# A change to a kernel

A Trainium2 kernel in raw Bass. Each change is traced through the code before it is run; then its result is given, and at the end why.

## The inputs

From the reference program:

~~~python
kernel_name = 'mk_prb_d4_jaxref_r8_b79cc8'
~~~

The reference program's inputs, by name, type and shape:

~~~text
L0_attn_x: float32 [16, 256, 128]
L0_attn_Wq: float32 [128, 128]
L0_attn_bq: float32 [128]
L0_attn_Wk: float32 [128, 128]
L0_attn_bk: float32 [128]
L0_attn_Wv: float32 [128, 128]
L0_attn_bv: float32 [128]
L0_attn_Wp: float32 [128, 128]
L0_attn_bp: float32 [128]
L0_ffn_kernel: bfloat16 [128, 128]
L0_ffn_input_scale: float32 [1]
L0_ffn_kernel_scale: float32 [1]
L0_ffn_bias: bfloat16 [128]
L1_attn_Wq: float32 [128, 128]
L1_attn_Wk: float32 [128, 128]
L1_attn_Wv: float32 [128, 128]
L1_attn_Wo: float32 [128, 128]
L1_attn_norm_w: float32 [16]
L1_ffn_U1: float32 [128, 32]
L1_ffn_V1: float32 [32, 512]
L1_ffn_b1: float32 [512]
L1_ffn_U2: float32 [512, 32]
L1_ffn_V2: float32 [32, 128]
L1_ffn_b2: float32 [128]
L2_attn_Wq: float32 [512, 128]
L2_attn_Wk: float32 [512, 128]
L2_attn_Wv: float32 [1024, 128]
L2_ffn_Wq: float32 [128, 128]
L2_ffn_routers: float32 [255, 128]
L2_ffn_leaf_keys: float32 [256, 128]
L2_ffn_leaf_values: float32 [256, 128]
L2_ffn_Wout_w: float32 [128, 128]
L2_ffn_Wout_b: float32 [128]
L3_attn_ln_g: float32 [128]
L3_attn_ln_b: float32 [128]
L3_attn_in_proj_w: float32 [512, 128]
L3_attn_conv_w: float32 [256, 4]
L3_attn_conv_b: float32 [256]
L3_attn_x_proj_w: float32 [40, 256]
L3_attn_dt_proj_w: float32 [256, 8]
L3_attn_dt_proj_b: float32 [256]
L3_attn_A_log: float32 [256, 16]
L3_attn_D: float32 [256]
L3_attn_out_proj_w: float32 [128, 256]
L3_attn_res_scale: float32 []
L3_ffn_Wqkv: float32 [6, 128, 3072]
L3_ffn_q_scale: float32 [6, 64]
L3_ffn_k_scale: float32 [6, 64]
L3_ffn_Wo: float32 [6, 1024, 128]
L3_ffn_ln_g: float32 [6, 128]
L3_ffn_ln_b: float32 [6, 128]
L3_ffn_W1: float32 [6, 128, 682]
L3_ffn_b1: float32 [6, 682]
L3_ffn_W2: float32 [6, 341, 128]
L3_ffn_b2: float32 [6, 128]
~~~

## The kernel

This version passes the check below. Parts that the changes do not touch are left out, as marked.

~~~python
import numpy as np
import concourse.bass as bass
from concourse import mybir
from contextlib import ExitStack
F32 = mybir.dt.float32
BF16 = mybir.dt.bfloat16
I32 = mybir.dt.int32
ALU = mybir.AluOpType
ACT = mybir.ActivationFunctionType
AX = mybir.AxisListType
P = 128
NSEQ, SEQ = 16, 256
TILES = SEQ // P
NT = NSEQ * TILES
EPS = 1e-5
NEG = -1e30
EXP_LN = "natural_log_exp_and_others"
class Stage:
# ... lines 19 to 22 left out
    def step(self, eng, name, fn, after=(), prev=(), dmas=0, dma="load", solo=False):
        assert name not in self.names, name
        self.names.add(name)
        self.steps.append((eng, name, fn, tuple(after), tuple(prev), dmas, dma, solo))
    def order(self, eng, names):
        place = {n: k for k, n in enumerate(names)}
        mine = sorted((s for s in self.steps if s[0] == eng), key=lambda s: place[s[1]])
        self.steps = mine + [s for s in self.steps if s[0] != eng]
# ... lines 31 to 36 left out
        for eng, name, _, _, _, dmas, dma, _ in steps:
# ... lines 38 to 56 left out
    def _write(self, steps, mark, count, turn, at):
        seen = {}
        for eng, name, fn, after, prev, dmas, dma, solo in steps:
# ... lines 60 to 70 left out
            for key, v in need.items():
# ... lines 72 to 75 left out
                e.wait_ge(self.sem(key), v if turn is None else turn * n + (v + n))
                waited = True
            if waited and solo and turn is not None:
# ... lines 79 to 89 left out
class Kernel:
    def __init__(self, nc, d, out, stages):
        self.nc, self.d, self.out, self.stages = nc, d, out, stages
    def sb(self, name, shape, dt=F32):
        return self.ctx.enter_context(self.nc.sbuf_tensor(f"{self.tag}_{name}", shape, dt))
# ... lines 95 to 107 left out
            self.ident = self.sb("ident", [P, P])
            self.identb = self.sb("identb", [P, P], BF16)
# ... lines 110 to 125 left out
    def layernorm(self, s, src, dst, name, after, prev=(), wprev=()):
# ... lines 127 to 141 left out
    def L0(self):
        nc, d, PS, X = self.nc, self.d, self.PS, self.X
        H, HD = 16, 8
        G = 4
# ... lines 146 to 153 left out
        sc = self.sb("sc", [P, 2])
# ... lines 155 to 159 left out
        qz = [self.sb(f"qz_{n}", [P, SEQ]) for n in ("p", "m", "r", "w")]
        def quantise(s, name, src, dst, w, scal, after, prev=(), first=None):
            xs, mg, r, t2 = (q[:, 0:w] for q in qz)
# ... lines 163 to 194 left out
        xq = self.sb("xq", [P, SEQ], BF16)
        yb = self.sb("yb", [P, TILES, P], BF16)
        qT = self.sb("qT", [P, SEQ])
        kT = self.sb("kT", [P, SEQ])
        qm = self.sb("qm", [P, H, SEQ])
        sm = self.sb("sm", [P, 2, G * SEQ])
        pT = self.sb("pT", [P, 2, G * SEQ])
        mx = self.sb("mx", [P, 2, G])
        ob = self.sb("ob", [P, TILES, H, HD])
        rl = self.sb("rl", [P, TILES, H])
        oT = self.sb("oT", [P, SEQ])
# ... lines 206 to 211 left out
        for n, (w, to, b) in enumerate((("q", qT, 0), ("k", kT, 1))):
# ... lines 213 to 231 left out
        def scores(u, qt, g):
            n = P * (qt + 1)
            def go(i):
                for h in range(G):
                    o = bank(u, qt)[:, h * n:h * n + n]
                    nc.tensor.matmul(o, qm[:, g * G + h, qt * P:qt * P + P], kT[:, 0:n], start=True, stop=False)
                    mm = nc.tensor.matmul(o[:, n - P:n], self.identb[:, :], cmaskb[:, :], start=False, stop=True)
                return mm
            s.step("pe", f"s_pe{u}", go, after=["k", f"qm{g * G + G - 1}"] + ([f"s_sub{u - 2}"] if u >= 2 else []) + ["q", "k"])
        def softmax(u, qt):
            n = P * (qt + 1)
            a = u % 2
            src = view(bank(u, qt), qt)
# ... lines 245 to 252 left out
        def turn(u, qt):
            n = P * (qt + 1)
            a = u % 2
            def go(i):
                for h in range(G):
                    for k in range(qt + 1):
                        c = h * (qt + 1) + k
                        mm = nc.tensor.transpose(PS[:, 4 + c // 4, (c % 4) * P:(c % 4 + 1) * P],
                                                 sm[:, a, h * n + k * P:h * n + k * P + P], self.ident[:, :])
                return mm
            s.step("pe", f"t_pe{u}", go, after=[f"s_exp{u}"] + ([f"t{u - 1}"] if u else ["v1", "xnT"]))
            s.step("act", f"t{u}", lambda i: nc.scalar.activation(
                pT[:, a, 0:G * n], PS[:, 4:6, :].rearrange("p b k -> p (b k)")[:, 0:G * n], ACT.Copy),
                after=[f"t_pe{u}"] + ([f"o_pe{u - 2}"] if u >= 2 else []), prev=[f"o_pe{len(units) - 2 + a}"])
        def output(u, qt, g):
            def go(i):
                for h in range(G):
                    hh = g * G + h
                    for k in range(qt + 1):
                        c = h * (qt + 1) + k
                        mm = nc.tensor.matmul(PS[:, 6 + qt, hh * (HD + 1):(hh + 1) * (HD + 1)], pT[:, u % 2, c * P:c * P + P],
# ... lines 274 to 284 left out
        last = len(units) - 1
# ... lines 286 to 308 left out
    def L1(self):
        nc, d, PS, X = self.nc, self.d, self.PS, self.X
        H, HD = 8, 16
# ... lines 312 to 338 left out
        kT = self.sb("kT", [P, SEQ])
# ... lines 340 to 346 left out
        oT = self.sb("oT", [P, SEQ])
# ... lines 348 to 356 left out
        for n, (w, to) in enumerate((("q", qT), ("k", kT))):
# ... lines 358 to 380 left out
        def out(i):
            for t in range(TILES):
                for h in range(H):
                    o = PS[:, 6 + t, h * (HD + 1):(h + 1) * (HD + 1)]
                    if t == 0:
                        mm = nc.tensor.matmul(o, sT[:, h, 0, :], vaug[:, 0, h, :], start=True, stop=True)
                    else:
                        nc.tensor.matmul(o, sT[:, h, 1, :], vaug[:, 0, h, :], start=True, stop=False)
                        mm = nc.tensor.matmul(o, sT[:, h, 2, :], vaug[:, 1, h, :], start=False, stop=True)
# ... lines 390 to 431 left out
        def back(i):
            for t in range(TILES):
                nc.tensor.matmul(PS[:, 5, t * P:t * P + P], oT[:, t * P:t * P + P], wt[:, 3, :], start=True, stop=True)
            for t in range(TILES):
                mm = nc.tensor.matmul(PS[:, 5, SEQ + t * P:SEQ + t * P + P], qr[:, t * P:t * P + P], v2[:, :], start=True, stop=True)
# ... lines 437 to 442 left out
    def L2(self):
        nc, d, PS, X = self.nc, self.d, self.PS, self.X
        H, R = 8, 64
        G = 4
        PAIRS = H // 2
        LEAVES, DEPTH = 256, 8
# ... lines 449 to 454 left out
        wo = self.sb("wo", [P, P])
        bo = self.sb("bo", [P, P])
        qz = self.sb("qz", [P, H, SEQ])
# ... lines 458 to 468 left out
        kT = self.sb("kT", [P, PAIRS, SEQ])
        v = self.sb("v", [P, TILES, H * P])
        sm = self.sb("sm", [P, 2, G, SEQ])
        pn = self.sb("pn", [P, 2, G, SEQ])
        pT = self.sb("pT", [P, 2, G * SEQ])
        mx = self.sb("mx", [P, 2, G])
        sl = self.sb("sl", [P, 2, G])
# ... lines 476 to 512 left out
        def scores(u, qt, g):
            def go(i):
                for h in range(G):
                    hh = g * G + h
                    mm = nc.tensor.matmul(bank(u)[:, h, :], qz[:, hh, qt * P:qt * P + P], kT[:, hh // 2, :], start=True, stop=True)
# ... lines 518 to 534 left out
        def turn(u):
            a = u % 2
            def go(i):
                for c in range(2 * G):
                    mm = nc.tensor.transpose(PS[:, 4 + c // 4, (c % 4) * P:(c % 4 + 1) * P],
                                             pn[:, a, c // 2, (c % 2) * P:(c % 2) * P + P], self.ident[:, :])
                return mm
            s.step("pe", f"t_pe{u}", go, after=[f"s_mul{u}"] + ([f"t{u - 1}"] if u else ["v0", "fqT", "ge"]))
            s.step("act", f"t{u}", lambda i: nc.scalar.activation(pT[:, a, :], PS[:, 4:6, :].rearrange("p b k -> p (b k)"), ACT.Copy),
                   after=[f"t_pe{u}"] + ([f"o_pe{u - 2}"] if u >= 2 else []), prev=[f"o_pe{2 + a}"])
        def output(u, qt, g):
            def go(i):
                for c in range(2 * G):
                    hh, k = g * G + c // 2, c % 2
                    mm = nc.tensor.matmul(PS[:, 6 + qt, 0:P], pT[:, u % 2, c * P:c * P + P], v[:, k, hh * P:(hh + 1) * P],
# ... lines 550 to 552 left out
        def gate():
# ... lines 554 to 561 left out
            for lev in range(DEPTH):
                n = 2 ** lev
                src = lp[lev % 2][:, :, 0:n]
# ... lines 565 to 590 left out
        s.step("pe", "w_pe", lambda i: [nc.tensor.matmul(PS[:, 6 + t, 0:P], rT[:, t * P:t * P + P], wo[:, :], start=False, stop=True) for t in range(TILES)][-1],
               after=["rT"])
        s.step("dve", "x1", lambda i: nc.vector.tensor_tensor(xs[:, :, :], xs[:, :, :], bo[:, :].unsqueeze(1).broadcast_to((P, TILES, P)), ALU.add), after=["ln_out1"])
        s.step("dve", "x_out", lambda i: nc.vector.tensor_tensor(seq_tiles(X, i), xs[:, :, :], PS[:, 6:8, 0:P], ALU.add), after=["x1", "w_pe"])
        s.run(NSEQ, table=EXP_LN)
    def L3a(self):
        nc, d, PS, X, Z = self.nc, self.d, self.PS, self.X, self.Z
        CH, NS, TAPS, DR = 2, 16, 4, 8
        G = 4
        UN = NS // G
# ... lines 601 to 606 left out
        wo = self.sb("wo", [P, CH, P])
# ... lines 608 to 620 left out
        s.step("sp", "in", lambda i: [
# ... lines 622 to 624 left out
            nc.sync.dma_start(wd[0:DR, :], d[pre + "dt_proj_w_T"]), nc.sync.dma_start(wo[:, :, :], d[pre + "out_proj_w_T"]),
# ... lines 626 to 628 left out
            after=["z0"], dmas=12)
        s.step("act", "ea", lambda i: nc.scalar.activation(na[:, :, :], al[:, :, :], ACT.Exp), after=["in"])
# ... lines 631 to 651 left out
        s.step("dve", "xs", lambda i: nc.vector.tensor_scalar(xs[:, :, :], seq_tiles(X, i), 1.0, None, ALU.mult), prev=["x_out"])
        self.layernorm(s, xs, xn, "ln", ["xs"], wprev=["lm_out1", "z_pe", "x1"])
        s.step("pe", "z_pe", lambda i: [nc.tensor.transpose(PS[:, 5, SEQ + t * P:SEQ + t * P + P], xn[:, t, :], self.ident[:, :]) for t in range(TILES)][-1],
               after=["ln_out1"], prev=["x_out"])
        def z_put(i):
            for r, c in ((slice(0, P // 2), 0), (slice(P // 2, P), 1)):
                op = nc.vector.tensor_scalar(Z[r, bass.ds(i, 1), c:c + SEQ], PS[r, 5, SEQ:2 * SEQ].unsqueeze(1), 1.0, None, ALU.mult)
# ... lines 659 to 661 left out
        s.step("pe", "xmT_pe", lambda i: [nc.tensor.transpose(PS[:, 4, t * P:t * P + P], xm[:, t, :], self.ident[:, :]) for t in range(TILES)][-1],
               after=["lm_out1"], prev=["dv1", "xmT"])
        s.step("act", "xmT", lambda i: nc.scalar.activation(xmT[:, :], PS[:, 4, 0:SEQ], ACT.Identity, bias=lg[:, 1:2], scale=lg[:, 0:1]),
# ... lines 665 to 668 left out
        s.step("act", "xp", lambda i: nc.scalar.activation(xp[:, :, PAD:PAD + SEQ], PS[:, 0, :].rearrange("p (c n) -> p c n", c=CH), ACT.Copy),
               after=["in_pe0"], prev=[f"cv{PAD}1"])
        s.step("act", "ze", lambda i: nc.scalar.activation(zg[:, :, :], PS[:, 1, :].rearrange("p (c n) -> p c n", c=CH), ACT.Exp, scale=-1.0),
               after=["in_pe1"], prev=["z_s"])
        for c in range(CH):
            s.step("dve", f"cv0{c}", lambda i, c=c: nc.vector.tensor_scalar(xc[:, c, :], xp[:, c, 0:SEQ], cw[:, c, 0:1], cb[:, c:c + 1], ALU.mult, ALU.add),
                   after=["xp"], prev=["y1%d" % c, "xd_pe"])
        for k in range(1, TAPS):
            for c in range(CH):
                s.step("dve", f"cv{k}{c}", lambda i, c=c, k=k: nc.vector.scalar_tensor_tensor(
                    xc[:, c, :], xp[:, c, k:k + SEQ], cw[:, c, k:k + 1], xc[:, c, :], ALU.mult, ALU.add), after=[f"cv{k - 1}{c}"])
        s.step("act", "xe", lambda i: nc.scalar.activation(xg[:, :, :], xc[:, :, :], ACT.Exp, scale=-1.0), after=[f"cv{PAD}0", f"cv{PAD}1"], prev=["x_s"])
        s.step("dve", "z_1", lambda i: nc.vector.tensor_scalar(zg[:, :, :], zg[:, :, :], 1.0, None, ALU.add), after=["ze"])
        s.step("dve", "z_r", lambda i: nc.vector.reciprocal(zg[:, :, :], zg[:, :, :]), after=["z_1"])
        s.step("dve", "z_s", lambda i: nc.vector.tensor_tensor(zs[:, :, :], zg[:, :, :], PS[:, 1, :].rearrange("p (c n) -> p c n", c=CH), ALU.mult),
               after=["z_r"], prev=["y2"])
        s.step("dve", "x_1", lambda i: nc.vector.tensor_scalar(xg[:, :, :], xg[:, :, :], 1.0, None, ALU.add), after=["xe"])
        s.step("dve", "x_r", lambda i: nc.vector.reciprocal(xg[:, :, :], xg[:, :, :]), after=["x_1"])
# ... lines 687 to 689 left out
        s.step("act", "xd", lambda i: nc.scalar.activation(xd[0:DR + 2 * NS, :], PS[0:DR + 2 * NS, 5, 0:SEQ], ACT.Copy), after=["xd_pe"],
# ... lines 691 to 693 left out
        for c in range(CH):
            s.step("dve", f"dv{c}", lambda i, c=c: nc.vector.tensor_scalar(dv[:, c, :], PS[:, 4, c * SEQ:(c + 1) * SEQ], db[:, c:c + 1], None, ALU.add),
# ... lines 696 to 698 left out
        s.step("act", "de", lambda i: nc.scalar.activation(de[:, :, :], de[:, :, :], ACT.Exp, scale=-1.0), after=["da"])
        s.step("act", "dl", lambda i: nc.scalar.activation(de[:, :, :], de[:, :, :], ACT.Ln, bias=1.0), after=["de"])
        s.step("dve", "dt", lambda i: nc.vector.scalar_tensor_tensor(dt[:, :, :], dv[:, :, :], 0.0, de[:, :, :], ALU.max, ALU.add),
               after=["dl"], prev=["dx", f"dA{UN - 1}"])
        s.step("dve", "dx", lambda i: nc.vector.tensor_tensor(dx[:, :, :], dt[:, :, :], xc[:, :, :], ALU.mult), after=["dt"], prev=[f"dbx{UN - 1}1"])
        def spread(u, first, b0):
            def go(i):
                for g in range(G):
                    r = first + u * G + g
                    mm = nc.tensor.matmul(PS[:, b0 + g // 2, (g % 2) * SEQ:(g % 2 + 1) * SEQ], self.ident[:, r:r + 1].broadcast_to((P, P)), xd[:, :],
                                          start=True, stop=True)
                return mm
            return go
        def sum_states(u):
            def go(i):
                for c in range(CH):
                    for g in range(G):
                        mm = nc.tensor.matmul(PS[:, 6 + c, 0:SEQ], self.ident[:, :], hc[:, c, g, :], start=(u == 0 and g == 0), stop=(u == UN - 1 and g == G - 1))
                return mm
            s.step("pe", f"y_pe{u}", go, after=[f"hc{u}0", f"hc{u}1"], prev=["y10", "y11"] if u == 0 else [])
        for u in range(UN):
            s.step("pe", f"b_pe{u}", spread(u, DR, 0), after=["xd"] + ([f"dbx{u - 1}0", f"dbx{u - 1}1"] if u else ["xp", "z_s"]))
            s.step("pe", f"c_pe{u}", spread(u, DR + NS, 2), after=["xd"] + ([f"hc{u - 1}0", f"hc{u - 1}1"] if u else []), prev=[] if u else [f"hc{UN - 1}1"])
            if u:
                sum_states(u - 1)
            def decay(i, u=u):
                for c in range(CH):
                    for g in range(G):
                        k = u * G + g
                        op = nc.scalar.activation(dA[:, c, g, 1:SEQ], dt[:, c, 1:SEQ], ACT.Exp, scale=na[:, c, k:k + 1])
                return op
            s.step("act", f"dA{u}", decay, after=["dt"] + ([f"h{u - 1}0", f"h{u - 1}1"] if u else []), prev=[] if u else [f"h{UN - 1}1"])
            for c in range(CH):
                s.step("dve", f"dbx{u}{c}", lambda i, c=c: nc.vector.tensor_tensor(
                    db_x[:, c, :, :], dx[:, c, :].unsqueeze(1).broadcast_to((P, G, SEQ)),
                    PS[:, 0:2, :].rearrange("p b (g n) -> p (b g) n", g=2), ALU.mult),
                    after=["dx", f"b_pe{u}"] + ([f"h{u - 1}{c}"] if u else []), prev=[] if u else [f"h{UN - 1}{c}"])
            for c in range(CH):
                s.step("dve", f"h{u}{c}", lambda i, c=c: nc.vector.tensor_tensor_scan(
                    flat(hs[:, c, :, :]), flat(dA[:, c, :, :]), flat(db_x[:, c, :, :]), 0.0, ALU.mult, ALU.add),
# ... lines 739 to 744 left out
        for c in range(CH):
            s.step("dve", f"y1{c}", lambda i, c=c: nc.vector.scalar_tensor_tensor(
                yT[:, c, :], xc[:, c, :], dd[:, c:c + 1], PS[:, 6 + c, 0:SEQ], ALU.mult, ALU.add), after=[f"y_pe{UN - 1}"], prev=["o_pe"])
        s.step("dve", "y2", lambda i: nc.vector.tensor_tensor(yT[:, :, :], yT[:, :, :], zs[:, :, :], ALU.mult), after=["y10", "y11"])
        s.step("pe", "o_pe", lambda i: [nc.tensor.matmul(PS[:, 5, t * P:t * P + P], yT[:, c, t * P:t * P + P], wo[:, c, :], start=(c == 0), stop=(c == CH - 1))
                                        for t in range(TILES) for c in range(CH)][-1], after=["y2", "xd"])
        s.step("dve", "x1", lambda i: nc.vector.tensor_tensor(xs[:, :, :], xs[:, :, :], xn[:, :, :], ALU.add), after=["lm_out1"])
        s.step("dve", "x_out", lambda i: nc.vector.scalar_tensor_tensor(
            seq_tiles(X, i).rearrange("p t d -> p (t d)"), PS[:, 5, 0:SEQ], res[:, :], xs[:, :, :].rearrange("p t d -> p (t d)"), ALU.mult, ALU.add),
            after=["x1", "o_pe"])
        s.run(NSEQ, table=EXP_LN)
    def L3f(self):
        nc, d, PS, X, Z = self.nc, self.d, self.PS, self.X, self.Z
        DEPTH, H, HD, WIN = 6, 16, 64, 32
        INNER = H * HD
        KEYS = 2 * WIN
        PAIRS = H // 2
        NW = P // WIN
        DI = int(P * 4 * 2 / 3)
        CHK = [(0, P), (P, P), (2 * P, DI - 2 * P)]
        QK_SCALE = 8.0
# ... lines 766 to 772 stand in the diff
        b2 = self.sb("b2", [P, 1])
        gb = self.sb("gb", [P, 2])
# ... lines 775 to 811 stand in the diff
        gg = self.sb("gg", [P, 3, GRP])
        hh = self.sb("hh", [P, 3, GRP])
        def at(name, l):
            a = d[pre + name][bass.ds(l, 1)]
            return a
        with nc.Fori(0, DEPTH) as l:
# ... lines 818 to 824 stand in the diff
                       nc.sync.dma_start(gb[:, 1:2], at("ln_b", l).rearrange("a (p b) -> (a p) b", b=1))]
                for c, (o, m) in enumerate(CHK):
                    out.append(nc.sync.dma_start(w2[0:m, c, :], at("W2", l)[:, o:o + m, :].rearrange("a p n -> (a p) n")))
                    for half in range(2):
                        out.append(nc.sync.dma_start(b1[0:m, half, c:c + 1], at("b1", l)[:, half * DI + o:half * DI + o + m].rearrange("a (p b) -> (a p) b", b=1)))
                for n, w in enumerate(("q_scale", "k_scale")):
                    out.append(nc.sync.dma_start(qks[:, 2 * n, :], at(w, l).broadcast_to((P, HD))))
                    for half in range(2):
# ... lines 833 to 839 stand in the diff
            s = self.stage()
            s.step("dve", "zc", lambda i: nc.vector.tensor_scalar(zc[:, :].unsqueeze(1), Z[:, bass.ds(i + 1, 1), 0:SEQ], 1.0, None, ALU.mult), prev=["p_pe1_5"])
            def front(t):
                for j in range(6):
                    n = 6 * t + j
                    b = n % 3
                    last = (n - 3) % 12
                    freed = [f"raw{last // 6}_{last % 6}"]
                    if j < 4:
                        w = wqkv[:, j * 512:(j + 1) * 512]
                    else:
                        w = wqkv[:, 2 * INNER:].rearrange("p (a h e) -> p h a e", h=2, e=HD)[:, j - 4, :, :]
                    s.step("pe", f"p_pe{t}_{j}", lambda i, b=b, w=w, t=t: nc.tensor.matmul(PS[:, b, :], zc[:, t * P:t * P + P], w, start=True, stop=True),
# ... lines 853 to 878 stand in the diff
                            to = slice(half * HD // 2, (half + 1) * HD // 2)
                            fr = slice((1 - half) * HD // 2, (2 - half) * HD // 2)
# ... lines 881 to 932 stand in the diff
                        out = []
                        for half in range(2):
                            for k in range(NW):
                                dst = vw[half * HD + part:half * HD + part + WIN, k + shift:k + shift + NW * (TILES - 1) + 1:NW, :]
                                out.append(nc.sync.dma_start(dst, v2[k * WIN:(k + 1) * WIN, :, half, :]))
# ... lines 938 to 980 stand in the diff
                return op
            s.step("dve", "zn", residual, after=["w_pe"], prev=["zput", "cent", "m_pe"])
            s.step("dve", "zput", lambda i: nc.vector.tensor_scalar(Z[:, bass.ds(i, 1), :], sT[:, :].unsqueeze(1), 1.0, None, ALU.mult), after=["zn"])
            s.step("pe", "m_pe", lambda i: nc.tensor.matmul(PS[:, 7, SEQ:2 * SEQ], mean[:, :], sT[:, 0:SEQ], start=True, stop=True), after=["zn"])
            s.step("dve", "cent", lambda i: nc.vector.tensor_tensor(xc[:, :], sT[:, 0:SEQ], PS[:, 7, SEQ:2 * SEQ], ALU.subtract), after=["m_pe"], prev=["fn2"])
            s.step("dve", "xq", lambda i: nc.vector.tensor_tensor(xq[:, :], xc[:, :], xc[:, :], ALU.mult), after=["cent"], prev=["v_pe"])
            s.step("pe", "v_pe", lambda i: nc.tensor.matmul(PS[:, 7, SEQ:2 * SEQ], mean[:, :], xq[:, :], start=True, stop=True), after=["xq"])
            s.step("act", "var", lambda i: nc.scalar.activation(rs[:, :], PS[:, 7, SEQ:2 * SEQ], ACT.Ln, bias=self.eps[:, :]), after=["v_pe"], prev=["fn1"])
            s.step("act", "rstd", lambda i: nc.scalar.activation(rs[:, :], rs[:, :], ACT.Exp, scale=-0.5), after=["var"])
# ... lines 990 to 1001 stand in the diff
            s = self.stage()
            for c, (o, m) in enumerate(CHK):
                s.step("pe", f"g_pe{c}", lambda i, c=c, o=o, m=m: nc.tensor.matmul(PS[0:m, 3 + c, :], w1[:, DI + o:DI + o + m], fn[:, bass.ds(i * GRP, GRP)],
                                                                                   start=True, stop=True), prev=[f"gg{c}"])
                s.step("pe", f"a_pe{c}", lambda i, c=c, o=o, m=m: nc.tensor.matmul(PS[0:m, c, :], w1[:, o:o + m], fn[:, bass.ds(i * GRP, GRP)],
                                                                                   start=True, stop=True), prev=[f"hh{c}"])
                s.step("act", f"gg{c}", lambda i, c=c, m=m: nc.scalar.activation(gg[0:m, c, :], PS[0:m, 3 + c, :], ACT.Gelu, bias=b1[0:m, 1, c:c + 1]),
                       after=[f"g_pe{c}"], prev=[f"hh{c}"])
                s.step("dve", f"hh{c}", lambda i, c=c, m=m: nc.vector.scalar_tensor_tensor(hh[0:m, c, :], PS[0:m, c, :], b1[0:m, 0, c:c + 1], gg[0:m, c, :], ALU.add, ALU.mult),
                       after=[f"a_pe{c}", f"gg{c}"], prev=["o_pe"])
            s.step("pe", "o_pe", lambda i: [nc.tensor.matmul(PS[:, 6, :], w2[0:m, c, :], hh[0:m, c, :], start=(c == 0), stop=(c == 2))
                                            for c, (o, m) in enumerate(CHK)][-1], after=["hh0", "hh1", "hh2"], prev=["z_out"])
            def add(i):
                for r, c in ((slice(0, HD), 0), (slice(HD, P), 1)):
                    for q in range(GRP // SEQ):
                        z = Z[r, bass.ds(i * (GRP // SEQ) + q, 1), c:c + SEQ].rearrange("p a n -> p (a n)")
                        op = nc.vector.scalar_tensor_tensor(z, PS[r, 6, q * SEQ:(q + 1) * SEQ], b2[r, :], z, ALU.add, ALU.add)
                return op
            s.step("dve", "z_out", add, after=["o_pe"])
            s.run(NT * P // GRP, table="gelu_and_others")
        zu = self.sb("zu", [P, SEQ])
        s = self.stage()
        def unshift(i):
            for r, c in ((slice(0, HD), 0), (slice(HD, P), 1)):
                op = nc.vector.tensor_scalar(zu[r, :].unsqueeze(1), Z[r, bass.ds(i, 1), c:c + SEQ], 1.0, None, ALU.mult)
            return op
        s.step("dve", "zu", unshift, prev=["pe"])
        s.step("pe", "pe", lambda i: [nc.tensor.transpose(PS[:, 0, t * P:t * P + P], zu[:, t * P:t * P + P], self.ident[:, :]) for t in range(TILES)][-1],
               after=["zu"], prev=["x_out"])
        s.step("dve", "x_out", lambda i: nc.vector.tensor_tensor(seq_tiles(X, i), seq_tiles(X, i), PS[:, 0, 0:SEQ].rearrange("p (t d) -> p t d", t=TILES), ALU.add),
               after=["pe"])
        s.run(NSEQ)
def constants():
    p = np.arange(P)
    c = {"c_ident": np.eye(P, dtype=np.float32)}
    c["c_causal"] = np.where(p[None, :] <= p[:, None], 0.0, NEG).astype(np.float32)
    c["c_causal01"] = (p[:, None] <= p[None, :]).astype(np.float32)
    c["c_head16"] = (p[:, None] // 8 == np.arange(16)[None, :]).astype(np.float32)
    c["c_head8"] = (p[:, None] // 16 == np.arange(8)[None, :]).astype(np.float32)
# ... lines 1041 to 1047 stand in the diff
    freqs = np.tile(pos[:, None] * (1.0 / 10000.0 ** (half / hd)).astype(np.float32)[None, :], (1, 2))
    power = ((pos - SEQ // 2) / (win // 2)).astype(np.float32)
    scale = np.tile(((half + 0.4 * hd) / (1.4 * hd)).astype(np.float32)[None, :] ** power[:, None], (1, 2))
    sign = np.where(np.arange(hd) < hd // 2, -1.0, 1.0).astype(np.float32)
    rot = np.stack([np.cos(freqs) * scale, np.sin(freqs) * scale * sign, np.cos(freqs) / scale, np.sin(freqs) / scale * sign], 1)
    c["c_rot"] = rot.reshape(TILES, P, 4, hd).swapaxes(0, 1).astype(np.float32)
    return c
def laid_out(x):
    def turn(a):
        return a.T
    def cols(n):
        return lambda a: a.reshape(n, -1, *a.shape[1:]).swapaxes(0, 1)
    def cols_t(n):
        return lambda a: a.T.reshape(n, -1, a.shape[0]).swapaxes(0, 1)
    how = {f"L{n}_attn_{w}": turn for n, ws in ((0, ("Wq", "Wk", "Wv", "Wp")), (1, ("Wq", "Wk", "Wv", "Wo")),
                                                  (2, ("Wq", "Wk", "Wv"))) for w in ws}
    how.update(L1_ffn_b1=cols(4), L2_ffn_Wq=turn, L2_ffn_routers=turn, L2_ffn_Wout_w=turn,
               L3_attn_in_proj_w=turn, L3_attn_x_proj_w=cols_t(2), L3_attn_dt_proj_w=turn,
               L3_attn_out_proj_w=cols_t(2), L3_attn_conv_w=cols(2), L3_attn_conv_b=cols(2), L3_attn_dt_proj_b=cols(2),
               L3_attn_A_log=cols(2), L3_attn_D=cols(2))
    return {(k + "_T" if k in how else k): how.get(k, lambda a: a)(np.asarray(v)) for k, v in x.items()
            if k != "L2_ffn_leaf_keys"}
def kernel(**inputs):
# ... lines 1071 to 1074 left out
    given = {k: np.ascontiguousarray(v) for k, v in laid_out(inputs).items()}
    for name, a in list(given.items()) + list(constants().items()):
        a = a.reshape(a.shape or (1,))
# ... lines 1078 to 1083 left out
~~~

## The check

Each version is built for the chip and then run in the instruction-level simulator with its race detector on. The run must end, and the outputs must be finite and agree with the reference within bounds. A version can fail by a data race, a semaphore race, a deadlock, NaN or inf, wrong values, a read of memory that it has not written, or a refusal by the build. The simulator fills memory that was never written with NaN and refuses most reads of bytes that still belong to an earlier tile.

## Change 1, to the kernel above

~~~diff
--- before.py
+++ after.py
@@ -766,7 +766,7 @@
         GRP = 4 * P
         pre = "L3_ffn_"
         wqkv = self.sb("wqkv", [P, 3 * INNER])
-        wo = self.sb("wo", [P, PAIRS, P])
+        wo = self.sb("wo", [P, PAIRS // 2, 2, P])
         w1 = self.sb("w1", [P, 2 * DI])
         w2 = self.sb("w2", [P, 3, P])
         b1 = self.sb("b1", [P, 2, 3])
@@ -775,37 +775,38 @@
         qks = self.sb("qks", [P, 4, HD])
         rotc = self.sb("rotc", [P, TILES, 4, HD])
         rot = self.sb("rot", [P, TILES, 4, HD])
-        lmask = self.sb("lmask", [P, TILES, KEYS])
-        lmaskb = self.sb("lmaskb", [P, TILES, PAIRS, KEYS], BF16)
+        lmask = self.sb("lmask", [P, TILES, 2, KEYS])
+        lmaskb = self.sb("lmaskb", [P, TILES, 2, PAIRS, KEYS], BF16)
         mean = self.sb("mean", [P, P])
         fn = self.sb("fn", [P, NT * P])
         sT = self.sb("sT", [P, SEQ + 1])
         qz = self.sb("qz", [P, TILES, PAIRS, 2, P])
         kT = self.sb("kT", [P, PAIRS, WIN + SEQ])
         vw = self.sb("vw", [P, TILES * NW + 1, PAIRS * HD])
+        pT = self.sb("pT", [P, 2 * PAIRS, 2, 2, WIN])
         s = self.stage()
-        s.step("sp", "in", lambda i: [nc.sync.dma_start(rotc[:, :, :, :], d["c_rot"]), nc.sync.dma_start(lmask[:, :, :], d["c_local"])], dmas=2)
+        s.step("sp", "in", lambda i: [nc.sync.dma_start(rotc[:, :, :, :], d["c_rot"]), nc.sync.dma_start(lmask[:, :, :, :], d["c_local"])], dmas=2)
         s.step("pool", "m0", lambda i: nc.gpsimd.memset(mean[:, :], 1.0 / P))
         s.step("pool", "m2", lambda i: nc.gpsimd.memset(sT[:, :], 0.0))
         s.step("pool", "m3", lambda i: nc.gpsimd.memset(qz[:, :, :, :, :], 0.0))
         s.step("pool", "m4", lambda i: nc.gpsimd.memset(kT[:, :, :], 0.0))
         s.step("pool", "m5", lambda i: nc.gpsimd.memset(vw[:, :, :], 0.0))
+        s.step("pool", "m6", lambda i: nc.gpsimd.memset(pT[:, :, :, :, :], 0.0))
         for t in range(TILES):
-            s.step("dve", f"lmaskb{t}", lambda i, t=t: nc.vector.tensor_copy(lmaskb[:, t, :, :], lmask[:, t, :].unsqueeze(1).broadcast_to((P, PAIRS, KEYS))), after=["in"])
+            for b in range(2):
+                s.step("dve", f"lmaskb{t}_{b}", lambda i, t=t, b=b: nc.vector.tensor_copy(lmaskb[:, t, b, :, :], lmask[:, t, b, :].unsqueeze(1).broadcast_to((P, PAIRS, KEYS))), after=["in"])
         s.run()
         zc = self.sb("zc", [P, SEQ])
         raw = self.sb("raw", [P, 2, 2 * INNER])
         sqr = self.sb("sqr", [P, 2 * INNER])
         ss = self.sb("ss", [P, 2, 2 * H])
-        t1 = self.sb("t1", [P, 2 * INNER])
         t2 = self.sb("t2", [P, 2 * INNER])
         v2 = self.sb("v2", [P, TILES, 2, PAIRS * HD])
-        sm = self.sb("sm", [P, PAIRS, 2, KEYS])
-        mx = self.sb("mx", [P, PAIRS, 2])
-        sl = self.sb("sl", [P, PAIRS, 2])
-        pT = self.sb("pT", [P, PAIRS, P])
-        ob = self.sb("ob", [P, PAIRS, 2, HD])
-        oT = self.sb("oT", [P, PAIRS, SEQ])
+        sm = self.sb("sm", [P, 2 * PAIRS, KEYS])
+        mx = self.sb("mx", [P, 2 * PAIRS])
+        sl = self.sb("sl", [P, 2 * PAIRS])
+        ob = self.sb("ob", [P, 2, PAIRS, HD])
+        oT = self.sb("oT", [P, TILES * 2, PAIRS // 2, 2, 2, WIN])
         xc = self.sb("xc", [P, SEQ])
         xq = self.sb("xq", [P, SEQ])
         rs = self.sb("rs", [P, SEQ])
@@ -818,7 +819,8 @@
             s = self.stage()
             def loads(i):
                 out = [nc.sync.dma_start(wqkv[:, :], at("Wqkv", l).rearrange("a p n -> (a p) n")),
-                       nc.sync.dma_start(wo[:, :, :], at("Wo", l).rearrange("a (c p) n -> p (a c) n", p=P)),
+                       *(nc.sync.dma_start(wo[r * HD:(r + 1) * HD, c, :, :], at("Wo", l).rearrange("a (c r h e) n -> (a c) r e h n", r=2, h=2, e=HD)[c, r])
+                         for r in range(2) for c in range(PAIRS // 2)),
                        nc.sync.dma_start(w1[:, :], at("W1", l).rearrange("a p n -> (a p) n")),
                        nc.sync.dma_start(b2[:, :], at("b2", l).rearrange("a (p b) -> (a p) b", b=1)),
                        nc.sync.dma_start(gb[:, 0:1], at("ln_g", l).rearrange("a (p b) -> (a p) b", b=1)),
@@ -833,7 +835,7 @@
                         to, fr = half * HD // 2, (1 - half) * HD // 2
                         out.append(nc.sync.dma_start(qks[:, 2 * n + 1, to:to + HD // 2], at(w, l)[:, fr:fr + HD // 2].broadcast_to((P, HD // 2))))
                 return out
-            s.step("sp", "w", loads, dmas=6 + 9 + 6)
+            s.step("sp", "w", loads, dmas=5 + PAIRS + 9 + 6)
             for t in range(TILES):
                 s.step("dve", f"rot{t}", lambda i, t=t: nc.vector.tensor_tensor(rot[:, t, :, :], rotc[:, t, :, :], qks[:, :, :], ALU.mult), after=["w"])
             s.run()
@@ -853,26 +855,21 @@
                            after=["zc"] + (freed if n >= 3 else []), prev=freed if n < 3 else [])
                     if j < 4:
                         s.step("act", f"raw{t}_{j}", lambda i, b=b, j=j, t=t: nc.scalar.activation(raw[:, t, j * 512:(j + 1) * 512], PS[:, b, :], ACT.Copy),
-                               after=[f"p_pe{t}_{j}"], prev=[f"rc{t}", f"rn{t}", f"sqr{t}"])
+                               after=[f"p_pe{t}_{j}", f"qk_pe{t}_{j}"])
                     else:
                         s.step("act", f"raw{t}_{j}", lambda i, b=b, j=j, t=t: nc.scalar.activation(v2[:, t, j - 4, :], PS[:, b, :], ACT.Copy),
                                after=[f"p_pe{t}_{j}"], prev=["vlow", "vhigh"])
-                s.step("pool", f"sqr{t}", lambda i, t=t: nc.gpsimd.tensor_tensor(sqr[:, :], raw[:, t, :], raw[:, t, :], ALU.mult),
+                s.step("act", f"sqr{t}", lambda i, t=t: nc.scalar.activation(sqr[:, :], raw[:, t, :], ACT.Square),
                        after=[f"raw{t}_3"] + (["ss0"] if t else []), prev=[] if t else ["ss1"])
                 s.step("dve", f"ss{t}", lambda i, t=t: nc.vector.tensor_reduce(ss[:, t, :], sqr[:, :].rearrange("p (h e) -> p h e", e=HD), AX.X, ALU.add),
-                       after=[f"sqr{t}", f"s_in{t}"], prev=[f"rq{t}"])
+                       after=[f"sqr{t}"], prev=[f"rq{t}"])
                 s.step("dve", f"sc{t}", lambda i, t=t: nc.vector.tensor_scalar(ss[:, t, :], ss[:, t, :], 1e-24, None, ALU.max), after=[f"ss{t}"])
                 s.step("act", f"sl{t}", lambda i, t=t: nc.scalar.activation(ss[:, t, :], ss[:, t, :], ACT.Ln), after=[f"sc{t}"])
                 s.step("act", f"sr{t}", lambda i, t=t: nc.scalar.activation(ss[:, t, :], ss[:, t, :], ACT.Exp, scale=-0.5), after=[f"sl{t}"])
                 def heads(a):
                     return a.rearrange("p (h e) -> p h e", e=HD)
                 s.step("dve", f"rq{t}", lambda i, t=t: nc.vector.tensor_tensor(
-                    heads(raw[:, t, INNER:]), heads(raw[:, t, INNER:]), ss[:, t, H:].unsqueeze(2).broadcast_to((P, H, HD)), ALU.mult), after=[f"sr{t}"])
-                def cosine(i, t=t):
-                    for n in range(2):
-                        op = nc.vector.tensor_tensor(heads(t1[:, n * INNER:(n + 1) * INNER]), heads(raw[:, t, n * INNER:(n + 1) * INNER]),
-                                                     rot[:, t, 2 * n, :].unsqueeze(1).broadcast_to((P, H, HD)), ALU.mult)
-                    return op
+                    heads(raw[:, t, :]), heads(raw[:, t, :]), ss[:, t, :].unsqueeze(2).broadcast_to((P, 2 * H, HD)), ALU.mult), after=[f"sr{t}"])
                 def sine(i, t=t):
                     for n in range(2):
                         for half in range(2):
@@ -881,52 +878,51 @@
                             op = nc.gpsimd.tensor_tensor(heads(t2[:, n * INNER:(n + 1) * INNER])[:, :, to], heads(raw[:, t, n * INNER:(n + 1) * INNER])[:, :, fr],
                                                          rot[:, t, 2 * n + 1, to].unsqueeze(1).broadcast_to((P, H, HD // 2)), ALU.mult)
                     return op
-                s.step("dve", f"rc{t}", cosine, after=[f"rq{t}"] + (["qk_pe0_3"] if t else ["qk_pe1_3"]))
+                def cosine(i, t=t):
+                    for n in range(2):
+                        a = heads(raw[:, t, n * INNER:(n + 1) * INNER])
+                        op = nc.vector.tensor_tensor(a, a, rot[:, t, 2 * n, :].unsqueeze(1).broadcast_to((P, H, HD)), ALU.mult)
+                    return op
                 s.step("pool", f"rn{t}", sine, after=[f"rq{t}"] + (["ra0"] if t else []), prev=[] if t else ["ra1"])
-                s.step("dve", f"ra{t}", lambda i: nc.vector.tensor_tensor(t1[:, :], t1[:, :], t2[:, :], ALU.add), after=[f"rc{t}", f"rn{t}"])
+                s.step("dve", f"rc{t}", cosine, after=[f"rn{t}"])
+                s.step("pool", f"ra{t}", lambda i, t=t: nc.gpsimd.tensor_tensor(raw[:, t, :], raw[:, t, :], t2[:, :], ALU.add), after=[f"rc{t}"])
             def turned(t):
                 for g in range(4):
                     b = 3 + g % 2
-                    s.step("pe", f"qk_pe{t}_{g}", lambda i, g=g, b=b: [nc.tensor.transpose(
-                        PS[:, b, c * P:c * P + P], t1[:, (4 * g + c) * P:(4 * g + c + 1) * P], self.ident[:, :]) for c in range(4)][-1],
-                        after=([f"qk{t}_{g - 2}"] if g >= 2 else ["oT0"] if t == 0 else []) + (["ra0"] if t == 0 else []),
-                        prev=["ra1", "oT1"] if t else [])
+                    s.step("pe", f"qk_pe{t}_{g}", lambda i, g=g, b=b, t=t: [nc.tensor.transpose(
+                        PS[:, b, c * P:c * P + P], raw[:, t, (4 * g + c) * P - 0:(4 * g + c + 1) * P], self.ident[:, :]) for c in range(4)][-1],
+                        after=([f"qk{t}_{g - 2}"] if g >= 2 else ["qk0_2", "qk0_3"] if t else []), prev=[f"ra{t}"] + (["oT1"] if t == 0 and g < 2 else []))
                     src = PS[:, b, :].rearrange("p (c n) -> p c n", n=P)
-                    last = ["s_pe0", "s_pe1"] if t == 0 else []
                     if g < 2:
                         def put(i, g=g, src=src, t=t):
                             for half in range(2):
                                 r = slice(half * HD, half * HD + HD)
                                 op = nc.scalar.activation(qz[r, t, 4 * g:4 * g + 4, half, :], src[r, :, :], ACT.Copy)
                             return op
-                        s.step("act", f"qk{t}_{g}", put, after=[f"qk_pe{t}_{g}"] + last, prev=["s_pe1"] if t else [])
+                        s.step("act", f"qk{t}_{g}", put, after=[f"qk_pe{t}_{g}"], prev=[f"s_pe{t}"])
                     else:
                         s.step("act", f"qk{t}_{g}", lambda i, g=g, t=t, src=src: nc.scalar.activation(
-                            kT[:, 4 * (g - 2):4 * (g - 1), WIN + t * P:WIN + (t + 1) * P], src, ACT.Copy), after=[f"qk_pe{t}_{g}"] + last, prev=["s_pe1"] if t else [])
+                            kT[:, 4 * (g - 2):4 * (g - 1), WIN + t * P:WIN + (t + 1) * P], src, ACT.Copy), after=[f"qk_pe{t}_{g}"], prev=["s_pe1"])
             def scores(t):
                 def go(i):
-                    for half in range(2):
-                        nc.tensor.matmul(PS[:, 5 + half, :], self.identb[:, :], lmaskb[:, t, :, :].rearrange("p a k -> p (a k)"), start=True, stop=False,
+                    for b in range(2):
+                        nc.tensor.matmul(PS[:, 5 + b, :], self.identb[:, :], lmaskb[:, t, b, :, :].rearrange("p a k -> p (a k)"), start=True, stop=False,
                                          skip_group_check=True)
-                    for w in range(NW):
-                        for h in range(H):
-                            mm = nc.tensor.matmul(PS[w * WIN:(w + 1) * WIN, 5 + h % 2, (h // 2) * KEYS:(h // 2 + 1) * KEYS],
-                                                  qz[:, t, h // 2, h % 2, w * WIN:(w + 1) * WIN], kT[:, h // 2, t * P + w * WIN:t * P + w * WIN + KEYS],
-                                                  start=False, stop=True, skip_group_check=True)
+                    for a in range(PAIRS):
+                        for w in range(NW):
+                            r = slice(w % 2 * HD, w % 2 * HD + HD)
+                            mm = nc.tensor.matmul(PS[r, 5 + w // 2, a * KEYS:(a + 1) * KEYS], qz[:, t, a, :, w * WIN:(w + 1) * WIN],
+                                                  kT[:, a, t * P + w * WIN:t * P + w * WIN + KEYS], start=False, stop=True, skip_group_check=True)
                     return mm
-                s.step("pe", f"s_pe{t}", go, after=["s_in0", "qk1_1", "qk1_3"] if t else [], prev=[] if t else ["qk0_1", "qk0_3", "on1"])
+                s.step("pe", f"s_pe{t}", go, after=["s_sub0", "qk1_1", "qk1_3"] if t else ["qk0_1", "qk0_3"], prev=[] if t else ["on1"])
             def softmax(t):
-                p3 = sm[:, :, :, :].rearrange("p a b k -> p (a b) k")
-                s.step("dve", f"s_in{t}", lambda i: nc.vector.tensor_tensor(
-                    sm[:, :, :, :].rearrange("p a b k -> p b a k"), PS[:, 5:7, :].rearrange("p b (a k) -> p b a k", k=KEYS),
-                    ss[:, t, 0:H].rearrange("p (a b) -> p b a", b=2).unsqueeze(3).broadcast_to((P, 2, PAIRS, KEYS)), ALU.mult),
-                    after=[f"s_pe{t}"] + (["pT_pe0"] if t else []), prev=[f"sr{t}"] + ([] if t else ["pT_pe1"]))
-                s.step("dve", f"s_max{t}", lambda i: nc.vector.tensor_reduce(mx[:, :, :], sm[:, :, :, :], AX.X, ALU.max), after=[f"s_in{t}"])
-                s.step("dve", f"s_sub{t}", lambda i: nc.vector.tensor_tensor(
-                    p3, p3, mx[:, :, :].rearrange("p a b -> p (a b)").unsqueeze(2).broadcast_to((P, H, KEYS)), ALU.subtract), after=[f"s_max{t}"])
-                s.step("act", f"s_exp{t}", lambda i: nc.scalar.activation(sm[:, :, :, :], sm[:, :, :, :], ACT.Exp, scale=QK_SCALE), after=[f"s_sub{t}"])
-                s.step("dve", f"s_sum{t}", lambda i: nc.vector.tensor_reduce(sl[:, :, :], sm[:, :, :, :], AX.X, ALU.add), after=[f"s_exp{t}"] + (["on0"] if t else []), prev=[] if t else ["on1"])
-                s.step("dve", f"s_inv{t}", lambda i: nc.vector.reciprocal(sl[:, :, :], sl[:, :, :]), after=[f"s_sum{t}"])
+                sc = PS[:, 5:7, :].rearrange("p b (a k) -> p (b a) k", k=KEYS)
+                s.step("dve", f"s_max{t}", lambda i: nc.vector.tensor_reduce(mx[:, :], sc, AX.X, ALU.max), after=[f"s_pe{t}"] + (["s_sub0"] if t else []), prev=[] if t else ["s_sub1"])
+                s.step("dve", f"s_sub{t}", lambda i: nc.vector.tensor_tensor(sm[:, :, :], sc, mx[:, :].unsqueeze(2).broadcast_to((P, H, KEYS)), ALU.subtract),
+                       after=[f"s_max{t}"] + (["pT_pe0", "s_sum0"] if t else []), prev=[] if t else ["pT_pe1", "s_sum1"])
+                s.step("act", f"s_exp{t}", lambda i: nc.scalar.activation(sm[:, :, :], sm[:, :, :], ACT.Exp, scale=QK_SCALE), after=[f"s_sub{t}"])
+                s.step("dve", f"s_sum{t}", lambda i: nc.vector.tensor_reduce(sl[:, :], sm[:, :, :], AX.X, ALU.add), after=[f"s_exp{t}"] + (["on0"] if t else []), prev=[] if t else ["on1"])
+                s.step("dve", f"s_inv{t}", lambda i: nc.vector.reciprocal(sl[:, :], sl[:, :]), after=[f"s_sum{t}"])
             def windows():
                 for nm, part, shift in (("vhigh", WIN, 0), ("vlow", 0, 1)):
                     def go(i, part=part, shift=shift):
@@ -938,43 +934,44 @@
                         return out
                     s.step("sp", nm, go, after=["raw0_5", "raw1_5", "o_pe1"], dmas=2 * NW, dma=nm)
             def back(t):
-                def turn(i):
-                    for a in range(PAIRS):
-                        mm = nc.tensor.transpose(PS[:, 3 + a // 4, (a % 4) * P:(a % 4 + 1) * P], sm[:, a, :, :].rearrange("p b k -> p (b k)"), self.ident[:, :])
-                    return mm
-                s.step("pe", f"pT_pe{t}", turn, after=[f"s_exp{t}"] + (["qk0_2", "qk0_3", "oT0"] if t else ["qk1_2", "qk1_3"]))
-                s.step("act", f"pT{t}", lambda i: nc.scalar.activation(pT[:, :, :].rearrange("p a n -> p (a n)"), PS[:, 3:5, :].rearrange("p b n -> p (b n)"), ACT.Copy),
-                       after=[f"pT_pe{t}"] + (["o_pe0"] if t else []), prev=[] if t else ["o_pe1"])
+                def turned_back(src):
+                    return [nc.tensor.transpose(PS[:, 3 + n // 4, (n % 4) * P:(n % 4 + 1) * P], src[:, 2 * n:2 * n + 2, :].rearrange("p a k -> p (a k)"), self.ident[:, :])
+                            for n in range(PAIRS)][-1]
+                s.step("pe", f"pT_pe{t}", lambda i: turned_back(sm), after=[f"s_exp{t}", "qk1_2", "qk1_3"] + (["oT0"] if t else []))
+                def spread(i):
+                    for p in range(2):
+                        for half in range(2):
+                            op = nc.scalar.activation(pT[half * HD:(half + 1) * HD, p:2 * PAIRS:2, :, half, :],
+                                                      PS[p * HD:(p + 1) * HD, 3:5, :].rearrange("p b (n w h q) -> p (b n) w h q", w=2, h=2, q=WIN)[:, :, :, half, :], ACT.Copy)
+                    return op
+                s.step("act", f"pT{t}", spread, after=[f"pT_pe{t}"] + (["o_pe0"] if t else []), prev=[] if t else ["o_pe1"])
                 def values(i):
                     for a in range(PAIRS):
                         for w in range(NW):
-                            for half in range(2):
-                                r = slice(half * HD, half * HD + HD)
-                                mm = nc.tensor.matmul(PS[w * WIN:(w + 1) * WIN, 5 + half, a * HD:(a + 1) * HD], pT[r, a, w * WIN:(w + 1) * WIN],
-                                                      vw[r, t * NW + w, a * HD:(a + 1) * HD], start=True, stop=True)
+                            mm = nc.tensor.matmul(PS[w % 2 * HD:w % 2 * HD + HD, 5 + w // 2, a * HD:(a + 1) * HD],
+                                                  pT[:, w // 2 * PAIRS + a, w % 2, :, :].rearrange("p h q -> p (h q)"),
+                                                  vw[:, t * NW + w, a * HD:(a + 1) * HD], start=True, stop=True)
                     return mm
-                s.step("pe", f"o_pe{t}", values, after=[f"pT{t}", "s_in1"] + (["on0"] if t else []), prev=["vlow", "vhigh"], solo=True)
+                s.step("pe", f"o_pe{t}", values, after=[f"pT{t}", "s_sub1"] + (["on0"] if t else []), prev=["vlow", "vhigh"], solo=True)
                 s.step("dve", f"on{t}", lambda i: nc.vector.tensor_tensor(
-                    ob[:, :, :, :].rearrange("p a b e -> p b a e"), PS[:, 5:7, :].rearrange("p b (a e) -> p b a e", e=HD),
-                    sl[:, :, :].rearrange("p a b -> p b a").unsqueeze(3).broadcast_to((P, 2, PAIRS, HD)), ALU.mult),
+                    ob[:, :, :, :].rearrange("p b a e -> p (b a) e"), PS[:, 5:7, :].rearrange("p b (a e) -> p (b a) e", e=HD),
+                    sl[:, :].unsqueeze(2).broadcast_to((P, H, HD)), ALU.mult),
                     after=[f"o_pe{t}", f"s_inv{t}"] + (["oT_pe0"] if t else []), prev=[] if t else ["oT_pe1"])
-                s.step("pe", f"oT_pe{t}", lambda i: [nc.tensor.transpose(PS[:, 3 + a // 4, (a % 4) * P:(a % 4 + 1) * P],
-                                                                         ob[:, a, :, :].rearrange("p b e -> p (b e)"), self.ident[:, :]) for a in range(PAIRS)][-1],
-                       after=[f"on{t}", f"pT{t}"])
-                s.step("act", f"oT{t}", lambda i: nc.scalar.activation(oT[:, :, t * P:(t + 1) * P], PS[:, 3:5, :].rearrange("p b (a n) -> p (b a) n", n=P), ACT.Copy),
-                       after=[f"oT_pe{t}"], prev=["w_pe"])
+                s.step("pe", f"oT_pe{t}", lambda i: turned_back(ob[:, :, :, :].rearrange("p b a e -> p (b a) e")), after=[f"on{t}", f"pT{t}"])
+                s.step("act", f"oT{t}", lambda i: nc.scalar.activation(oT[:, 2 * t:2 * t + 2, :, :, :, :].rearrange("p b n w h q -> p (b n w h q)"),
+                                                                       PS[:, 3:5, :].rearrange("p b n -> p (b n)"), ACT.Copy), after=[f"oT_pe{t}"], prev=["w_pe"])
             for t in range(TILES):
                 front(t)
-            turned(0)
             windows()
             begins = set(s.names)
-            turned(1)
+            for t in range(TILES):
+                turned(t)
             for t in range(TILES):
                 scores(t)
                 softmax(t)
                 back(t)
-            s.step("pe", "w_pe", lambda i: [nc.tensor.matmul(PS[:, 7, 0:SEQ], wo[:, a, :], oT[:, a, :], start=(a == 0), stop=(a == PAIRS - 1))
-                                            for a in range(PAIRS)][-1], after=["oT0", "oT1"], prev=["var"])
+            s.step("pe", "w_pe", lambda i: [nc.tensor.matmul(PS[:, 7, 0:SEQ], wo[:, n, h, :], oT[:, :, n, :, h, :], start=(n + h == 0), stop=(n + h == PAIRS // 2))
+                                            for n in range(PAIRS // 2) for h in range(2)][-1], after=["oT0", "oT1"], prev=["var"])
             def residual(i):
                 for r, c in ((slice(0, HD), slice(0, SEQ)), (slice(HD, P), slice(1, SEQ + 1))):
                     op = nc.vector.tensor_tensor(sT[r, c].unsqueeze(1), Z[r, bass.ds(i, 1), c], PS[r, 7, 0:SEQ].unsqueeze(1), ALU.add)
@@ -990,12 +987,12 @@
             s.step("dve", "fn1", lambda i: nc.vector.tensor_tensor(xc[:, :], xc[:, :], rs[:, :], ALU.mult), after=["rstd"])
             s.step("dve", "fn2", lambda i: nc.vector.tensor_scalar(fn[:, bass.ds(i * SEQ, SEQ)], xc[:, :], gb[:, 0:1], gb[:, 1:2], ALU.mult, ALU.add), after=["fn1"])
             each = range(6)
-            s.order("pe", ["s_pe0"] + [f"p_pe0_{j}" for j in each] + [f"qk_pe1_{g}" for g in range(4)] + ["s_pe1", "pT_pe0", "o_pe0"] + [f"p_pe1_{j}" for j in each]
-                    + ["oT_pe0"] + [f"qk_pe0_{g}" for g in range(4)] + ["pT_pe1", "o_pe1", "oT_pe1", "w_pe", "m_pe", "v_pe"])
-            s.order("act", ["raw0_0", "raw0_1", "raw0_2", "s_exp0", "raw0_3", "raw0_4", "raw0_5"] + [f"qk1_{g}" for g in range(4)] + ["pT0", "sl0", "sr0", "s_exp1"]
-                    + [f"raw1_{j}" for j in each] + ["oT0"] + [f"qk0_{g}" for g in range(4)] + ["sl1", "sr1", "pT1", "oT1", "var", "rstd"])
-            s.order("dve", ["zc", "s_in0", "s_max0", "s_sub0", "s_sum0", "s_inv0", "ss0", "sc0", "s_in1", "s_max1", "s_sub1", "rq0", "rc0", "on0", "s_sum1", "s_inv1",
-                            "ra0", "ss1", "sc1", "rq1", "rc1", "on1", "ra1", "zn", "zput", "cent", "xq", "fn1", "fn2"])
+            s.order("pe", ["qk_pe0_0", "qk_pe0_1", "p_pe0_0", "qk_pe0_2", "qk_pe0_3", "p_pe0_1", "qk_pe1_0", "qk_pe1_1", "p_pe0_2", "s_pe0", "qk_pe1_2", "qk_pe1_3", "p_pe0_3", "p_pe0_4",
+                           "s_pe1", "pT_pe0", "p_pe0_5", "o_pe0", "p_pe1_0", "oT_pe0", "pT_pe1", "p_pe1_1", "o_pe1", "p_pe1_2", "p_pe1_3", "oT_pe1", "p_pe1_4", "w_pe", "p_pe1_5", "m_pe", "v_pe"])
+            s.order("act", ["qk0_0", "qk0_1", "raw0_0", "qk0_2", "qk0_3", "raw0_1", "qk1_0", "qk1_1", "raw0_2", "qk1_2", "qk1_3", "raw0_3", "raw0_4", "s_exp0", "pT0", "raw0_5",
+                            "sqr0", "s_exp1", "raw1_0", "oT0", "sl0", "sr0", "pT1", "raw1_1", "raw1_2", "raw1_3", "sqr1", "oT1", "raw1_4", "sl1", "sr1", "raw1_5", "var", "rstd"])
+            s.order("dve", ["zc", "s_max0", "s_sub0", "s_sum0", "s_inv0", "s_max1", "s_sub1", "on0", "ss0", "sc0", "s_sum1", "s_inv1", "rq0", "on1", "rc0", "ss1", "sc1", "rq1", "rc1",
+                            "zn", "zput", "cent", "xq", "fn1", "fn2"])
             s.run(part=begins, at=-1, table=EXP_LN)
             s.run(NSEQ - 1, table=EXP_LN)
             s.run(part=s.names - begins, at=NSEQ - 1, table=EXP_LN)
@@ -1041,7 +1038,9 @@
     q, k = p[:, None] % 32, np.arange(64)[None, :]
     seen = (k >= q) & (k <= q + 32)
     first = seen & ((p[:, None] >= 32) | (k >= 32))
-    c["c_local"] = np.where(np.stack([first, seen], 1), 0.0, NEG).astype(np.float32)
+    local = np.where(np.stack([first, seen], 1), 0.0, NEG).astype(np.float32)
+    local = local.reshape(2, 2, 1, 32, TILES, 64).repeat(2, axis=2)
+    c["c_local"] = np.ascontiguousarray(local.transpose(1, 2, 3, 4, 0, 5)).reshape(P, TILES, 2, 64)
     hd, win = 64, 32
     half = np.arange(0, hd, 2, dtype=np.float32)
     pos = np.arange(SEQ, dtype=np.float32)
~~~

### Trace

1. Hunks in order.
- `wo` becomes [P,4,2,P]. `lmask`/`lmaskb` gain a bank axis. `pT` becomes [P,16,2,2,32], moves to setup and is zeroed by pool step `m6`. `t1` goes, and `sm`, `mx`, `sl`, `ob`, `oT` are reshaped.
- The `wo` load becomes 8 DMAs, with a new `dmas` count.
- `raw{t}_j` now waits on `qk_pe{t}_{j}`. `sqr` moves from pool to ACT. `rq` normalises q and k, `rc` works in place, and `ra` moves to pool.
- The transposes read `raw`. `turned(0)` leaves `begins`. Scores use 64-row outputs in banks 5 and 6. `s_in` is removed.
- `pT_pe`, `pT`, `o_pe`, `on`, `oT_pe`, `oT`, `w_pe` get new layouts. All three orders are rewritten. `c_local` is permuted on the host.

2. Space per partition. `lmask` +512, `lmaskb` +2048, `pT` 4096 to 8192 (+4096), `t1` -8192. `sm` (16*64), `oT` (4*4*2*2*32 = 2048 words) and `wo` keep their sizes. The net is -1536 bytes, so space shrinks.

3. DMA count of `loads`. wqkv, w1, b2 and two gb make 5; wo makes 2*4 = 8 = `PAIRS`; the `CHK` loop gives 3*3 = 9; the scales give 2*3 = 6. The total of 28 equals `5 + PAIRS + 9 + 6`. Each wo source `[c, r]` of "(a c) r e h n" is [64,2,128] and the destination is [64,2,128]. Row r*64+e, slot c,h holds head 4c+2r+h.

4. Is the mask laid out as the scores are? `reshape(2,2,1,32,TILES,64)` is (w//2, w%2, 1, q, t, k). The repeat adds half, and transpose(1,2,3,4,0,5) gives (w%2, half, q), t, w//2, k. The scores write `PS[r, 5 + w // 2, a*KEYS...]` with r = w%2*64 and stationary `qz[:, t, a, :, w*WIN...]`, whose 64 columns are (half, q). For w=3: rows 64..127, bank 6, mask b=1. They match.

5. Do the score matmuls add onto the mask? The mask matmul has start=True over all 128 partitions and 512 columns of a bank, and sets every bit there. Each score matmul has start=False and adds, as the Trainium skill's PSUM page describes for set bits. No start=True falls into banks 5 or 6 in between. Both halves of `qz` off the diagonal stay zero from `m3`, so contraction over 128 rows keeps heads apart. The stationary operand has free dims 2 and 32, strides 128 and 1; that is an ordinary element pattern with partitions in dim 0, and 64 output partitions start at 0 or 64.

6. Softmax. `sc` merges b (step 512) with a (step 64, count 8), so index 8b+a. `s_max` and `s_sub` each have one PSUM tensor input. `mx`, `sm` and `sl` share the index 8b+a. Normalising q now happens in `rq` over all 32 heads of `ss[:, t, :]`, replacing the factor that `s_in` applied. `QK_SCALE` stays in `s_exp`.

7. Transposed probabilities. Block n takes sm[2n:2n+2], giving rows (a%2, k), columns (w%2, h, q), n = 4b + a//2. `spread` copies p, half to `pT[half*HD.., p:2*PAIRS:2, :, half, :]`: 16 slots in steps of 2, slot 2n+p = 8b+a. Both sides are [64,8,2,32]. `values` reads slot `w // 2 * PAIRS + a`, the same one. Input rows p*64 and output rows half*64 can differ; both start on a quadrant with 64 partitions, and the ScalarE page names no rule against it. The off-diagonal blocks of `pT` are read by the 128-row contraction: who writes them? `m6` zeroes them, and no later line touches half != h blocks. They hold zero on every layer.

8. Output. o_pe gives row (w%2,h,q), bank w//2, columns a*64+e, head 2a+h, with `vw` rows h*64+k. `on` multiplies by `sl` at index 8b+a. The transpose gives row (a%2)*64+e, block 4b+a//2. `oT[:, 2t:2t+2]` flattened is (b,n,w,h,q), equal to banks 3:5. `w_pe` reads `oT[:, :, n, :, h, :]`: (2t+b, w%2, q) gives column t*128 + w*32 + q, 256 in all. Row head is 4n+2r+h, matching step 3. The start is at n=h=0; the stop at n+h=4 happens only for n=3, h=1.

9. Rotary in place. `rn` reads the normalised `raw` into `t2`; `rc` waits for `rn{t}`, so it cannot overwrite before the sine reads. `ra` waits for `rc`, which follows `rn`, so `t2` is landed. Pool order is rn0, ra0, rn1, ra1, and rn1 waits on ra0. All cores work on their own partitions.

10. Is `raw` overwritten early? `raw{t}_j` writes columns 512j, `qk_pe{t}_g` reads columns 512g, and the wait pairs them. `qk_pe` waits on prev `ra{t}`, which follows sqr, ss, rq, rn, rc of that tile, so all older readers are covered. In the -1 part qk_pe has not run; how a part treats such a name is in omitted lines, though windows already name `o_pe1` that way.

11. Banks 3/4. qk_pe0_0/1 wait on prev oT1; qk_pe0_2/3 on qk0_0/1; qk_pe1_0/1 on qk0_2 and qk0_3; qk_pe1_2/3 on qk1_0/1; pT_pe0 on qk1_2, qk1_3; oT_pe0 on pT0; pT_pe1 on oT0; oT_pe1 on pT1. Banks 5/6: s_pe0 on prev on1, s_pe1 on s_sub0, o_pe0 on s_sub1, o_pe1 on on0. Every reuse has a reader wait.

12. Buffers. `qz` waits on prev s_pe{t}, `kT` on prev s_pe1. s_pe0 reads kT columns up to 96+64 = 160 = WIN+P, only tile 0; s_pe1 adds qk1_3. `sm`: s_sub1 waits on pT_pe0 and s_sum0, s_sub0 on both prev twins. `pT`: o_pe0 and prev o_pe1. `sqr`: sqr1 after ss0, sqr0 prev ss1. `ob`: oT_pe0 and prev oT_pe1. `oT`: prev w_pe.

13. Could the new orders deadlock? In a middle turn: PE reaches p_pe0_4 needing raw0_1, already past. s_pe1 needs s_sub0, which needs s_pe0. pT_pe0 needs s_exp0, which sits behind raw0_4 (p_pe0_4 issued). o_pe0 needs pT0 and s_sub1 (s_pe1, pT_pe0, s_sum0). p_pe1_0 needs raw0_3. oT_pe0 needs on0. ACT sl0 needs sc0, behind on0, ss0 (sqr0 earlier). pT1 needs pT_pe1, after oT0. p_pe1_3 needs raw1_0, and raw1_3 then frees sqr1. oT_pe1 needs on1 behind rq0 (sr0). w_pe needs oT1. p_pe1_5 follows, then raw1_5. zn sits behind rc1, which needs sr1 and rn1. var comes after v_pe. No cycle. Every step name of PE, ACT and DVE appears once in its list.

14. `ACT.Square` under `EXP_LN`: the Trainium skill's ScalarE page says cheap functions fill every set and gives square the same 1-ulp budget as relu and identity, but does not list square by name. That leaves a small risk.

15. Weighing: no fault was found in layout, waits or order. The riskiest new access is the 128-row read of `pT`, half of it never written by `spread`; it is closed by `memset(pT[:, :, :, :, :], 0.0)`. Residual doubt lies in the two-dimensional stationary operand, Square's table set and the omitted part logic. The forecast is a pass.

Verdict before the run: it passes the check (chance of passing: 85 in 100).

### Result

The version was refused by the build.

~~~text
AssertionError: matmul: the stationary operand (lhsT) lowers to [[4096, 128], [128, 2], [1, 32]], which must be a [K, M] pattern with exactly one free dimension (got 3 dims including the partition dim); slice or rearrange lhsT so its free dims merge (the compiler back end: "RHS AP can only have one free dimension")
  line 997, in L3f: s.run(NSEQ - 1, table=EXP_LN)
  line 49, in run: self._write(steps, mark, count, turn, turn)
  line 80, in _write: out = fn(at)
  line 914, in go: mm = nc.tensor.matmul(PS[r, 5 + w // 2, a * KEYS:(a + 1) * KEYS], qz[:, t, a, :, w * WIN:(w + 1) * WIN],
~~~

## Trying a fix

Step 5 saw "free dims 2 and 32, strides 128 and 1" and wrongly called them ordinary; the message's [128, 2] and [1, 32] are those two, from `qz[:, t, a, :, w * WIN:(w + 1) * WIN]`. A repair can put the halves of each window side by side, in declaration, writer and reader.

~~~diff
--- before.py
+++ after.py
@@ -781,5 +781,5 @@
         fn = self.sb("fn", [P, NT * P])
         sT = self.sb("sT", [P, SEQ + 1])
-        qz = self.sb("qz", [P, TILES, PAIRS, 2, P])
+        qz = self.sb("qz", [P, TILES, PAIRS * NW, 2, WIN])
         kT = self.sb("kT", [P, PAIRS, WIN + SEQ])
         vw = self.sb("vw", [P, TILES * NW + 1, PAIRS * HD])
@@ -898,5 +898,6 @@
                             for half in range(2):
                                 r = slice(half * HD, half * HD + HD)
-                                op = nc.scalar.activation(qz[r, t, 4 * g:4 * g + 4, half, :], src[r, :, :], ACT.Copy)
+                                op = nc.scalar.activation(qz[r, t, 4 * g * NW:4 * (g + 1) * NW, half, :],
+                                                          src[r, :, :].rearrange("p c (w q) -> p (c w) q", q=WIN), ACT.Copy)
                             return op
                         s.step("act", f"qk{t}_{g}", put, after=[f"qk_pe{t}_{g}"], prev=[f"s_pe{t}"])
@@ -912,5 +913,5 @@
                         for w in range(NW):
                             r = slice(w % 2 * HD, w % 2 * HD + HD)
-                            mm = nc.tensor.matmul(PS[r, 5 + w // 2, a * KEYS:(a + 1) * KEYS], qz[:, t, a, :, w * WIN:(w + 1) * WIN],
+                            mm = nc.tensor.matmul(PS[r, 5 + w // 2, a * KEYS:(a + 1) * KEYS], qz[:, t, a * NW + w, :, :].rearrange("p h q -> p (h q)"),
                                                   kT[:, a, t * P + w * WIN:t * P + w * WIN + KEYS], start=False, stop=True, skip_group_check=True)
                     return mm
~~~

Each stationary operand becomes 64 adjacent words, in the same (half, q) order. `qz` keeps 4096 words per partition and five axes, so `m3` still zeroes it; the copies move [64, 16, 32] on both sides and leave the off-diagonal halves zero. Waits and mask stay. A later refusal could still show: `w_pe` streams three free dims, but as the moving operand, and `spread` crosses partitions. A pass is likelier than not. Chance of passing: 82 in 100.

The patched version passed the check.

The run confirms that with the two halves of each window stored side by side the score matmuls build, and that the new layout gives values within the bounds; the patched version was not run on a chip. The patch cures the fault, adds no wait and gives up no part of the change. Storing the halves side by side is one repair, not the only one: a matmul per half, as in the replaced code, also has one free dimension, but gives up the 64-row outputs. `w_pe` and `spread`, which the forecast held as risks, passed unchanged.

## Why change 1 failed

The deciding rule comes from the message: outside `perf_mode=DoubleRow`, which takes a 3D pattern, a stationary operand is a [K, M] pattern with exactly one free dimension, so two free dims are legal only where they merge, the outer step being inner step times inner count. The replaced score matmul met it by taking one half, `h % 2`, at a time. The change takes both halves at once, to get 64 output rows, but left `qz` in the old layout.

On a chip. The build refuses this version, so no program exists and nothing reaches a chip.

The trace in hindsight. Step 5 tested the partition rule and never whether the two free dims merge: with an inner run of 32 words the outer step would have had to be 32.

The printed code gave the contrast. In the same change `values` passes `pT[:, w // 2 * PAIRS + a, w % 2, :, :].rearrange("p h q -> p (h q)")`, whose steps 32 and 1 do merge. Step 15 listed the "two-dimensional stationary operand" as residual doubt but ranked the `pT` zero blocks above it.

Step 14's doubt about `ACT.Square` named no fault; the patched version keeps that activation and passes.

To carry over. When a change makes a matmul's stationary slice span a further axis, or alters the layout it is cut from, write out its [step, count] pairs and check that the free dims merge into one, meaning the outer step equals inner step times inner count. The moving operand's shape says nothing about this.
